# A change to a kernel

A Trainium2 kernel in raw Bass. Each change is traced through the code before it is run; then its result is given, and at the end why.

## The inputs

From the reference program:

~~~python
kernel_name = 'mk_gnn_ffn_d2_gnn_r8_1ed52c'
~~~

The reference program's inputs, by name, type and shape:

~~~text
x: float32 [6250, 256]
src: int32 [106250]
dst: int32 [106250]
edge_weight: float32 [106250]
L0_gnn_W6: float32 [256, 256]
L0_gnn_b6: float32 [256]
L0_gnn_W7: float32 [256, 256]
L0_gnn_b7: float32 [256]
L0_gnn_Wp: float32 [256, 256]
L0_gnn_bp: float32 [256]
L0_ffn_Wr: float32 [256, 8]
L0_ffn_br: float32 [8]
L0_ffn_W1: float32 [8, 256, 512]
L0_ffn_b1: float32 [8, 512]
L0_ffn_W2: float32 [8, 512, 256]
L0_ffn_b2: float32 [8, 256]
L0_ffn_gamma: float32 [256]
L0_ffn_beta: float32 [256]
L1_gnn_W1: float32 [256, 256]
L1_gnn_b1: float32 [256]
L1_gnn_W2: float32 [256, 256]
L1_gnn_b2: float32 [256]
L1_ffn_gate_w: float32 [256, 8]
L1_ffn_gate_b: float32 [8]
L1_ffn_w1: float32 [8, 256, 1024]
L1_ffn_b1: float32 [8, 1024]
L1_ffn_w2: float32 [8, 1024, 256]
L1_ffn_b2: float32 [8, 256]
~~~

## The kernel

This version passes the check below. Parts that the changes do not touch are left out, as marked.

~~~python
import concourse.bass as bass
from concourse import mybir
from contextlib import ExitStack
N = 6250
D = 256
NE = 106250
P = 128
NT = -(-N // P)
NP = NT * P
LAST = N - (NT - 1) * P
U = 7
RL = 4 * U
GROUPS = ((0, 2), (2, 4), (4, 5), (5, 6), (6, 7))
NI = NT // U
KC = D // P
ROW1 = D + 4
Q = 4
RS_ = 8
PX = (NT - 1) * D // (Q * ROW1)
ROUND = RS_ + PX
PXT = -(-PX * Q * ROW1 // D)
# ... lines 22 to 36 left out
BK = 4
EC = NB * P
E0, F0 = 8, 512
E1, F1 = 8, 1024
FC0, FC1 = F0 // P, F1 // P
CAP = -(-(5 * N) // (4 * E1))
RB = -(-CAP // P)
LASTR = CAP - (RB - 1) * P
HALF = (CAP + 1) // 2
DUMP = E1 * CAP
CLEAR = -(-DUMP // (16 * P))
GT = U * P
DG = D + E1
# ... lines 50 to 69 left out
def gnn_ffn(nc, x, src, dst, edge_weight, W6, b6, W7, b7, Wp, bp, Wr, br, W1a, b1a, W2a, b2a, gamma, beta,
# ... lines 71 to 77 left out
    tab1 = nc.dram_tensor("tab1", [NP, ROW1], f32).ap()
# ... lines 79 to 81 left out
    slots_x = nc.dram_tensor("slots_x", [DUMP + NP, ROW1], f32).ap()
# ... lines 83 to 87 left out
    with ctx:
# ... lines 89 to 92 left out
        X = sb("X", [P, NT * D])
        ACC = sb("ACC", [P, (NT + 1) * D])
# ... lines 95 to 99 left out
        XIN = sb("XIN", [P, U * D])
        XT = sb("XT", [P, U * D])
# ... lines 102 to 108 left out
        IDN = sb("IDN", [P, P])
# ... lines 110 to 129 left out
        IDB = sb("IDB", [P, 2 * RB], i32)
# ... lines 131 to 148 left out
        GWS = sb("GWS", [P, KC * E1])
        CNT = sb("CNT", [P, NT])
        FILL = sb("FILL", [P, ROW1])
        GBS = sb("GBS", [P, E1])
        GSUM = sb("GSUM", [P, E1])
        B1S = sb("B1S", [P, 2 * FC0])
        B1L = sb("B1L", [P, E1 * FC1])
        PSA = ctx.enter_context(nc.psum_tensor("PSA", [P, 8 * 512], f32))
        PS = [PSA[:, b * 512:(b + 1) * 512] for b in range(8)]
        def slot_t(u):
            return PS[u % BK][:, 0:D]
        def slot_o(u):
            return PS[BK + u % BK][:, 0:D]
# ... lines 162 to 174 left out
        ROWS = [WORK[:, j * ROW1:(j + 1) * ROW1] for j in range(RS_ * Q)]
        DEGO = WORK[:, 0:RS_ * Q * ROW1].rearrange("p (j w) -> p j w", w=ROW1)
        ROWS_X = [X[:, j * ROW1:(j + 1) * ROW1] for j in range(PX * Q)]
        DEGO_X = X[:, 0:PX * Q * ROW1].rearrange("p (j w) -> p j w", w=ROW1)
        DIB = WORK[:, RS_ * Q * ROW1:RS_ * Q * ROW1 + NPW]
        DIB_END = DIB[:, NP:NPW]
        DEGROW = DIB[0:2, :]
        assert RS_ * Q * ROW1 + NPW <= 14912
# ... lines 183 to 189 left out
        SELD, PLACES = PS[6][:, 0:Q * W], PS[7][:, 0:P]
# ... lines 191 to 201 left out
        HID = [XIN, XT]
# ... lines 203 to 206 left out
        XG = [WORK[:, RS_ * Q * ROW1 + k * D:RS_ * Q * ROW1 + (k + 1) * D] for k in range(2)]
        W1S = WORK[:, 0:2 * KC * F0]
        W2S = WORK[:, 2048:2048 + 2 * FC0 * D]
        XT0 = WORK[:, 4096:4096 + KC * GT]
        H0 = WORK[:, 5888:5888 + 2 * FC0 * GT]
        B2P = ACC[:, 0:2 * D]
        H1 = WORK[:, 0:FC1 * CAP]
        XT1 = WORK[:, 7824:7824 + KC * CAP]
        YS = WORK[:, 9780:9780 + 2 * RB * D]
        W1L = ACC[:, 0:2 * KC * F1]
        W2L = ACC[:, 4096:4096 + 2 * FC1 * D]
        RBF = ACC[:, 8192:8192 + 2 * RB * ROW1]
# ... lines 219 to 221 left out
        WGT = MV[:, 0:2 * RB]
        NX = NT * E1
# ... lines 224 to 227 left out
        NY = E1 * (NT + len(GROUPS))
# ... lines 229 to 232 left out
        RING = [WORK[:, u * ROW1:(u + 1) * ROW1] for u in range(RL)]
        RINGS = WORK[:, 0:RL * ROW1].rearrange("p (u d) -> p u d", d=ROW1)
        assert RL * ROW1 <= 8960
# ... lines 236 to 252 left out
        s_xin, s_xtp, s_xt = sem("tile_in"), sem("tile_transposed"), sem("transposed_tile_copied")
# ... lines 254 to 276 left out
        s_up, s_hid = sem("up_product"), sem("hidden_ready")
# ... lines 278 to 287 left out
        s_lw = [sem(f"expert_loaded_{k}") for k in range(2)]
        s_1t, s_1x, s_1u = sem("rows_transposed"), sem("rows_copied"), sem("up1_product")
        s_1h, s_1d, s_1y = sem("hidden1_ready"), sem("down1_product"), sem("y_taken")
# ... lines 291 to 297 left out
        NU = 2 * FC0 * 2
        NU1 = FC1 * 2
        PARTS = ((0, RB - 1, P), (RB - 1, RB, LASTR))
# ... lines 301 to 318 left out
        def by_expert(v):
            return v.rearrange("p (t e) -> p t e", e=E1)
# ... lines 321 to 333 left out
        def slot_f(t, n):
            return PS[8 - turned(n) + t % turned(n)][:, 0:D]
        def slot_p(t):
            return PS[t % BK][:, 0:D]
        def slot_6(t):
            return PS[t % 3][:, 0:DG]
        def slot_n(n):
            return PS[4 + n % 2][:, 0:D]
        def slot_g(n):
            return PS[6][:, n * E1:(n + 1) * E1]
        def gate_of(j):
            return PS[3]
        def counts_of(v, j):
            first, end = GROUPS[j]
            return v[:, E1 * (U * first + j):E1 * (U * end + j + 1)]
        def slots_of(v, j):
            return counts_of(v, j).rearrange("p (e s) -> p s e", e=E1)
# ... lines 351 to 356 left out
        def slot_d(t):
            return PS[3 + t % 3][:, 0:D]
        @block.sync
        def _(sp):
# ... lines 361 to 396 left out
            sp.dma_start(GBS[:, :], gate_b.rearrange("(a d) -> a d", a=1).to_broadcast([P, E1])).then_inc(s_par, 16)
# ... lines 398 to 406 left out
            sp.dma_start(tab1_v[:, :, D:ROW1], DOX[:, :].rearrange("p (h c) -> p h c", c=4)).then_inc(s_dost, 16)
            sp.wait_ge(s_const, 13)
            for k in range(CLEAR):
                sp.dma_start(slots_x[k * 16 * P:(k + 1) * 16 * P, :].rearrange("(t p) d -> p t d", p=P),
                             FILL[:, :].rearrange("p (a d) -> p a d", a=1).to_broadcast([P, 16, ROW1])).then_inc(s_zf, 16)
            with nc.allow_non_contiguous_dma(reason="8192 elements, once"):
                for e in range(E1):
                    sp.dma_start(B1L[:, e * FC1:(e + 1) * FC1], b1[e].rearrange("(f p) -> p f", p=P))\
# ... lines 415 to 433 left out
            for k, e in enumerate(chosen):
                sp.dma_start(W1S[:, k * KC * F0:(k + 1) * KC * F0].rearrange("p (k f) -> p k f", k=KC),
                             W1a[bass.ds(e, 1), :, :].rearrange("e (k p) f -> p (e k) f", p=P)).then_inc(s_fw, 16)
                with nc.allow_non_contiguous_dma(reason="512 elements, once"):
                    sp.dma_start(B1S[:, k * FC0:(k + 1) * FC0],
                                 b1a[bass.ds(e, 1), :].rearrange("e (f p) -> p (e f)", p=P)).then_inc(s_fw, 16)
            for k, e in enumerate(chosen):
                sp.dma_start(W2S[:, k * FC0 * D:(k + 1) * FC0 * D].rearrange("p (k f) -> p k f", k=FC0),
# ... lines 442 to 450 left out
            def load_expert(e):
                k = e % 2
                sp.dma_start(W1L[:, k * KC * F1:(k + 1) * KC * F1].rearrange("p (k f) -> p k f", k=KC),
                             w1[e].rearrange("(k p) f -> p k f", p=P)).then_inc(s_lw[k], 16)
                sp.dma_start(W2L[:, k * FC1 * D:(k + 1) * FC1 * D].rearrange("p (k f) -> p k f", k=FC1),
                             w2[e].rearrange("(k p) f -> p k f", p=P)).then_inc(s_lw[k], 16)
                sp.dma_start(B2L[k][:, :], b2[e:e + 1, :].to_broadcast([P, D])).then_inc(s_lw[k], 16)
# ... lines 458 to 469 left out
            for e in range(E1):
                k = e % 2
                if e >= 2:
                    sp.wait_ge(s_1y, RB * (e - 1))
                if e:
                    load_expert(e)
                for r0, r1, rows in PARTS:
                    sp.dma_start(RBF[0:rows, (k * RB + r0) * ROW1:(k * RB + r1) * ROW1]
                                 .rearrange("p (r d) -> p r d", d=ROW1),
                                 slots_x[e * CAP + r0 * P:e * CAP + (r1 - 1) * P + rows, :]
                                 .rearrange("(r p) d -> p r d", p=rows)).then_inc(s_lw[k], 16)
        @block.gpsimd
        def _(po):
            for tile, value in ((IDN, 0.0), (ONE, 1.0), (EPSL, EPS_LN), (EPSD, EPS_DEG), (ZERO, 0.0), (VALID, 1.0)):
                po.memset(tile[:, :], value).then_inc(s_const, 1)
            po.memset(FILL[:, 0:D], 0.0).then_inc(s_const, 1)
            po.memset(FILL[:, D:ROW1], float(N)).then_inc(s_const, 1)
# ... lines 487 to 489 left out
            po.affine_select(out=IDN[:, :], in_=IDN[:, :], compare_op=ALU.not_equal, fill=1.0, base=0,
# ... lines 491 to 495 left out
            def gather_edges(layer, tab, width):
                for g in range(NGR):
# ... lines 498 to 507 left out
                    for k, rows in enumerate(rows_of(layer, g)):
                        c = Q * g + k
                        po.indirect_dma_start(
                            out=rows[:, 0:width], out_offset=None, in_=tab[:, :],
# ... lines 512 to 553 left out
            gather_edges(0, tab1, ROW1)
            gather_wide(tab1, ROW1)
# ... lines 556 to 564 left out
            po.iota(E8I.bitcast(i32), pattern=[[0, NT], [1, E1]], base=0, channel_multiplier=0).then_inc(s_nid, 1)
# ... lines 566 to 574 left out
            def tokens(n):
                rows = min(P, CAP - n % RB * P)
                col = n // RB % 2 * RB + n % RB
                return rows, bass.IndirectOffsetOnAxis(ap=IDB[0:rows, col:col + 1].bitcast(u32), axis=0)
            po.wait_ge(s_by, 16 * NI)
            po.wait_ge(s_out, 16 * (NI + 1))
            for n in range(E1 * RB + BEHIND):
                if n < E1 * RB:
                    rows, which = tokens(n)
                    po.wait_ge(s_idb, n // RB + 1)
                    if n >= U:
                        po.wait_ge(s_sum, n - U + 1)
                    po.indirect_dma_start(out=XIN[0:rows, n % U * D:(n % U + 1) * D], out_offset=None,
                                          in_=before_y[:, :], in_offset=which).then_inc(s_xg[n % U], 16)
                if n >= BEHIND:
                    m = n - BEHIND
                    rows, which = tokens(m)
                    col = m // RB % 2 * RB + m % RB
                    po.wait_ge(s_sum, m + 1)
                    po.indirect_dma_start(out=out[:, :], out_offset=which, in_=YS[0:rows, col * D:(col + 1) * D],
                                          in_offset=None, bounds_check=N - 1, oob_is_err=False)\
                        .then_inc(s_ys[m // RB % 2], 16)
            for k in range(2):
                po.wait_ge(s_ys[k], 16 * RB * (E1 // 2))
        @block.tensor
        def _(pe):
# ... lines 601 to 603 left out
            for a, blk in enumerate((E_SF, E_DF, E_W)):
                for k in range(NB):
                    last = pe.transpose(PS[2 * a + k // 4][:, (k % 4) * P:(k % 4 + 1) * P], blk[:, k * P:(k + 1) * P],
                                        IDN[:, :])
                last.then_inc(s_et, 1)
            pe.wait_ge(s_es, 1)
            hsrc = PS[0][0:LOW, 0:HIGH]
# ... lines 611 to 625 left out
            for g in range(NGR):
                k, n = divmod(g, RS_)
# ... lines 628 to 631 left out
                last = degree_sums(PS[1 + k % 4][0:2, n * W:(n + 1) * W], EWO[:, 2 * Q * g:2 * Q * (g + 1)],
# ... lines 633 to 638 left out
            with pe.If(window_count(ENG.PE, NG) > 0):
                with pe.Fori(0, NGR) as g:
                    extra = window_count(ENG.PE, g)
                    with pe.If(extra > 0):
                        with pe.Fori(0, extra):
                            pe.wait_ge(s_dmx, pe.snap(wide))
                            degree_sums(PS[1][0:2, 0:W], EWX, SDG).then_inc(s_dpe, 1)
# ... lines 646 to 652 left out
            def product(chosen, tiles, h):
                for j, rows in enumerate(tiles):
                    last = pe.matmul(PS[h][:, 0:D], chosen[:, j * P:(j + 1) * P], rows[:, 0:D],
                                     start=(j == 0), stop=(j == Q - 1))
                return last
            def turn_node(n):
# ... lines 659 to 662 left out
                for c in range(KC):
                    rows = X[:, n * D + c * P:n * D + (c + 1) * P] if n < NT else \
                        WG[:, (n - NT) * DG + c * P:(n - NT) * DG + (c + 1) * P]
                    last = pe.transpose(slot_n(n)[:, c * P:(c + 1) * P], rows, IDN[:, :])
                last.then_inc(s_lt, 1)
            def gate_node(n):
                if n < NT + KC:
                    pe.wait_ge(s_lc, n + 1)
                for c in range(KC):
                    last = pe.matmul(slot_g(n), XG[n % 2][:, c * P:(c + 1) * P] if n < NT + KC else ONE[:, :],
                                     GWS[:, c * E1:(c + 1) * E1], start=(c == 0), stop=(c == KC - 1))
                last.then_inc(s_gate, 1)
            def gate_step(g):
                n, turn = divmod(g, 3)
# ... lines 677 to 689 left out
                        gate_step(g)
                with pe.If(window_count(ENG.PE, NG) > 0):
                    with pe.Fori(0, NGR) as g:
                        extra = window_count(ENG.PE, g)
                        with pe.If(extra > 0):
                            pe.wait_ge(s_rr, pe.snap(turn))
                            pe.nop()
                            pe.reg_add(turn, turn, 16 * Q)
                            with pe.Fori(0, extra):
                                pe.wait_ge(s_mx, pe.snap(more))
                                product(SELX, ROWS[0:Q], 0).then_inc(s_pe, 1)
                                pe.reg_add(more, more, 1)
                        pe.nop()
                    pe.nop()
                pe.wait_ge(s_sums, layer + 1)
            def turn_sums(t, n):
                if t >= turned(n):
                    pe.wait_ge(s_ft, NT * n + t - turned(n) + 1)
                for c in range(KC):
                    last = pe.transpose(slot_f(t, n)[:, c * P:(c + 1) * P], sums(t)[:, c * P:(c + 1) * P], IDN[:, :])
                last.then_inc(s_tt, 1)
            def tile_products(w, used, taken, n):
                for t in range(BK - 1):
                    turn_sums(t, n)
                for t in range(NT):
                    if t + BK - 1 < NT:
                        turn_sums(t + BK - 1, n)
                    pe.wait_ge(s_ft, NT * n + t + 1)
                    if t >= BK:
                        pe.wait_ge(taken, t - BK + 1)
                    for c in range(KC):
                        last = pe.matmul(slot_p(t), FT[t % BK][:, c * P:(c + 1) * P], w[:, c * D:(c + 1) * D],
                                         start=(c == 0), stop=(c == KC - 1))
                    last.then_inc(used, 1)
            pe.wait_ge(s_span, 1)
            sum_edges(0)
            tile_products(WA, s_u2, s_a2, 0)
            pe.wait_ge(s_a2, NT)
            sum_edges(1)
            def third_up(i):
                pe.wait_ge(s_ft, NT + U * (i + 1))
                for n in range(4 * i, 4 * i + 4):
                    hf, fo = n // 2 % 2, n % 2
                    if n >= 3:
                        pe.wait_ge(s_h7, n - 2)
                    for c in range(KC):
                        last = pe.matmul(PS[n % 3][:, 0:GT // 2], WB[:, c * D + fo * P:c * D + (fo + 1) * P],
                                         SFT[i % 2][:, c * GT + hf * (GT // 2):c * GT + (hf + 1) * (GT // 2)],
                                         start=(c == 0), stop=(c == KC - 1))
                    last.then_inc(s_u3, 1)
            def third_down(i):
                pe.wait_ge(s_h7, 4 * (i + 1))
                for u in range(U):
                    t = U * i + u
                    if t >= 3:
                        pe.wait_ge(s_a3, t - 3 + 1)
                    for c in range(KC):
                        last = pe.matmul(slot_d(t), H7T[i % 2][:, c * GT + u * P:c * GT + (u + 1) * P],
                                         WC[:, c * D:(c + 1) * D], start=(c == 0), stop=(c == KC - 1))
                    last.then_inc(s_d3, 1)
                    if i + 2 < NI:
                        turn_sums(t + 2 * U, 1)
            pe.wait_ge(s_w, 48)
            for t in range(2 * U):
                turn_sums(t, 1)
            third_up(0)
            for i in range(NI):
                if i + 1 < NI:
                    third_up(i + 1)
                third_down(i)
            pe.wait_ge(s_a3, NT)
            pe.wait_ge(s_run, 1)
            for c in range(KC):
                for k in range(2):
                    pe.matmul(PS[5][:, c:c + 1], RUN[k][:, c * P:(c + 1) * P], ONE[:, 0:1], start=(k == 0), stop=False)
                last = pe.matmul(PS[5][:, c:c + 1], ONE[:, :], NEG, start=False, stop=True)
            last.then_inc(s_tot, 1)
            pe.wait_ge(s_par, 144)
            pe.wait_ge(s_mean, 1)
            for c in range(KC):
# ... lines 770 to 785 stand in the diff
                    fe, hf = q // 2, q % 2
                    if q >= 4:
                        pe.wait_ge(s_hid, NU * i + q - 3)
                    for c in range(KC):
                        w = ((fe // FC0) * KC + c) * F0 + (fe % FC0) * P
                        last = pe.matmul(PS[q % 4][:, 0:GT // 2], W1S[:, w:w + P],
                                         XT0[:, c * GT + hf * (GT // 2):c * GT + (hf + 1) * (GT // 2)],
# ... lines 793 to 814 stand in the diff
                down_products(i)
            pe.wait_ge(s_od, NT)
            sum_edges(2)
            pe.wait_ge(s_w2, 64)
            tile_products(WA, s_u5, s_a5, 2)
            pe.wait_ge(s_a5, NT)
            sum_edges(3)
            def positions(j):
                a, b = 0, E1 * (U * (GROUPS[j][1] - GROUPS[j][0]) + 1)
                if j:
                    pe.wait_ge(s_pos, j)
                pe.wait_ge(s_oh, j + 1)
                pe.matmul(gate_of(j)[:, 256:256 + b - a], TRI[:, :], counts_of(OH, j), start=True, stop=False)
                pe.matmul(gate_of(j)[:, 256:256 + b - a], ONE[:, :], counts_of(CUM, j), start=False, stop=True)\
                    .then_inc(s_cum, 1)
            pe.wait_ge(s_lc, NT + KC + 4)
            for t in range(BK - 1):
                turn_sums(t, 3)
            for t in range(NT):
                if t + BK - 1 < NT:
                    turn_sums(t + BK - 1, 3)
                pe.wait_ge(s_ft, NT * 3 + t + 1)
                if t >= 3:
                    pe.wait_ge(s_a6, t - 2)
                for c in range(KC):
                    last = pe.matmul(slot_6(t), FT[t % BK][:, c * P:(c + 1) * P], WG[:, c * DG:(c + 1) * DG],
                                     start=(c == 0), stop=(c == KC - 1))
                last.then_inc(s_u6, 1)
                for j, (i0, i1) in enumerate(GROUPS):
                    if t == U * i1 + 3:
# ... lines 845 to 864 stand in the diff
                    if q >= 4:
                        pe.wait_ge(s_1h, NU1 * e + q - 3)
                    for c in range(KC):
                        w = (k * KC + c) * F1 + f * P
                        last = pe.matmul(PS[q % 4][:, 0:hn], W1L[:, w:w + P],
# ... lines 870 to 886 stand in the diff
            ac.wait_ge(s_pad, 4)
            ac.dma_start(X[:, 0:full * D].rearrange("p (t d) -> p t d", d=D),
                         x[0:full * P, :].rearrange("(t p) d -> p t d", p=P)).then_inc(s_x, 16)
            ac.dma_start(X[0:LAST, full * D:NT * D], x[full * P:N, :]).then_inc(s_x, 16)
            ac.wait_ge(s_const, 13)
            def deviation_of_batch(i, n):
                ac.wait_ge(s_vb, NI * n + i + 1)
                ac.activation(SD[:, U * i:U * (i + 1)].rearrange("p (t a) -> p t a", a=1),
                              MV[:, 2 * U * i:2 * U * (i + 1)].rearrange("p (t c) -> p t c", c=2)[:, :, 1:2],
                              ACT.Sqrt, bias=EPSL[:, :]).then_inc(s_sb, 1)
            def normalise_first(t):
                if t >= 2 * U and t % U == 0:
                    ac.wait_ge(s_stg, t - U)
                ac.activation(stage(t), X[:, t * D:(t + 1) * D], ACT.Identity, bias=NMR[:, t:t + 1],
                              scale=RS[:, t:t + 1]).then_inc(s_put, 1)
            for b in range(NBT):
                ac.wait_ge(s_hs, b + 1)
                if b >= 2:
                    ac.wait_ge(s_hp, b - 1)
                for j in range(HB - PB):
                    k, c = b % 2 * HB + j, HB * b + j
                    last = ac.activation(LOWW[:, k * LOW:(k + 1) * LOW], LO[:, k * LOW:(k + 1) * LOW], ACT.Copy,
                                         scale=EW[:, c:c + 1])
                last.then_inc(s_hw, 1)
                i, step = divmod(b - FIRST - LAP, LAP)
                if step == 0 and 0 <= i < NI:
                    deviation_of_batch(i, 0)
                i, step = divmod(b - FIRST - LAP - 4, LAP)
                if 0 <= i < NI and step < U:
                    if not step:
                        ac.wait_ge(s_nmx, i + 1)
                    normalise_first(U * i + step)
            ac.wait_ge(s_metad, 32)
            ac.wait_ge(s_hp, NBT)
            ac.activation(ACC[:, 3 * SET:(NT + 1) * D], ZERO[:, :].to_broadcast([P, (NT + 1) * D - 3 * SET]), ACT.Copy)\
                .then_inc(s_sz, 1)
            def roots(g):
                h = slice(Q * (g % 4), Q * (g % 4 + 1))
                ac.wait_ge(s_prd, g + 1)
                ac.activation(DRT[:, h], PRD[:, h], ACT.Sqrt, bias=EPSD[:, :]).then_inc(s_dr, 1)
            def scale_selection(g):
                ac.wait_ge(s_nm, g + 1)
                for j in range(Q):
                    part = SEL[g % NS][:, j * P:(j + 1) * P]
                    last = ac.activation(part, part, ACT.Copy, scale=NRM[:, Q * g + j:Q * g + j + 1])
                last.then_inc(s_scl, 1)
            def copy_turned(into, t, n):
                ac.wait_ge(s_tt, NT * n + t + 1)
                ac.activation(into, by_block(slot_f(t, n)), ACT.Copy).then_inc(s_ft, 1)
            for g in range(3):
                roots(g)
            for g in range(2):
                scale_selection(g)
            for g in range(NGR):
                if g + 3 < NGR:
                    roots(g + 3)
                if g + 2 < NGR:
                    scale_selection(g + 2)
            turn = ac.alloc_register("wide_turn")
            ac.reg_mov(turn, 1)
            with ac.If(window_count(ENG.Activation, NG) > 0):
                with ac.Fori(0, NGR) as g:
                    with ac.If(window_count(ENG.Activation, g) > 0):
                        ac.wait_ge(s_rp, ac.snap(turn))
                        ac.activation(DRT[:, 0:Q], PRD[:, 0:Q], ACT.Sqrt, bias=EPSD[:, :]).then_inc(s_rs, 1)
                        ac.reg_add(turn, turn, 1)
                    ac.nop()
                ac.nop()
            ac.wait_ge(s_cnt, 1)
            ac.activation(DINV[:, :], CNT[:, :], ACT.Sqrt).then_inc(s_root, 1)
            for m in range(NT + BK - 1):
                if m < NT:
                    if m >= BK:
                        ac.wait_ge(s_u2, m - BK + 1)
                    copy_turned(by_block(FT[m % BK]), m, 0)
                t = m - BK + 1
                if t < 0:
                    continue
                i = t // U
                ac.wait_ge(s_a2, t + 1)
# ... lines 967 to 977 left out
            for n in range(4 * NI):
# ... lines 979 to 982 left out
                ac.activation(H7T[i % 2][:, fo * GT + hf * (GT // 2):fo * GT + (hf + 1) * (GT // 2)],
                              PS[n % 3][:, 0:GT // 2], ACT.Relu, bias=B7C[:, fo:fo + 1]).then_inc(s_h7, 1)
# ... lines 985 to 996 left out
            def copy_rows(i):
                for u in range(U):
                    t = U * i + u
                    ac.wait_ge(s_xtp, t + 1)
                    ac.activation(by_block(XT0)[:, :, u * P:(u + 1) * P], by_block(slot_t(t)), ACT.Copy)\
                        .then_inc(s_xt, 1)
            def gelus(i):
                for q in range(NU):
                    fe, hf = q // 2, q % 2
                    ac.wait_ge(s_up, NU * i + q + 1)
                    ac.activation(H0[:, fe * GT + hf * (GT // 2):fe * GT + (hf + 1) * (GT // 2)],
                                  PS[q % 4][:, 0:GT // 2], ACT.Gelu, bias=B1S[:, fe:fe + 1]).then_inc(s_hid, 1)
# ... lines 1009 to 1028 left out
            def lengths(i):
                for u in range(U):
                    t = U * i + u
                    ac.wait_ge(s_a5, t + 1)
                    last = ac.activation(TU[:, u * D:(u + 1) * D], HID[i % 2][:, u * D:(u + 1) * D], ACT.Square,
# ... lines 1034 to 1037 left out
            def stage_scaled(i):
                ac.wait_ge(s_nrv, i + 1)
                for u in range(U):
                    t = U * i + u
                    ac.activation(sums(t), HID[i % 2][:, u * D:(u + 1) * D], ACT.Copy, scale=NRV[:, t:t + 1])\
# ... lines 1043 to 1061 left out
            def exponents(j):
                a, b = U * GROUPS[j][0] * E1, U * GROUPS[j][1] * E1
# ... lines 1064 to 1071 left out
            ac.activation(LG, PS[6][:, 0:NX], ACT.Copy).then_inc(s_lc, 1)
# ... lines 1073 to 1086 left out
            for e in range(E1):
                for r in range(RB):
                    ac.wait_ge(s_1t, RB * e + r + 1)
                    if e and r == 0:
                        ac.wait_ge(s_1u, NU1 * e)
                    rows = min(P, CAP - r * P)
                    ac.activation(by_block(XT1)[:, :, r * P:r * P + rows],
                                  by_block(PS[r % BK][:, 0:D])[:, :, 0:rows], ACT.Copy)\
                        .then_inc(s_1x, 1)
                if e:
                    ac.wait_ge(s_1d, RB * e)
                else:
                    ac.wait_ge(s_b1, 16 * E1)
                for q in range(NU1):
                    f, h0, hn = q // 2, (q % 2) * HALF, (HALF, CAP - HALF)[q % 2]
                    ac.wait_ge(s_1u, NU1 * e + q + 1)
                    ac.activation(H1[:, f * CAP + h0:f * CAP + h0 + hn],
                                  PS[q % 4][:, 0:hn], ACT.Relu, bias=B1L[:, e * FC1 + f:e * FC1 + f + 1])\
                        .then_inc(s_1h, 1)
        @block.vector
        def _(ve):
# ... lines 1108 to 1139 left out
            for a, (into, n) in enumerate(((SRC, 1), (DST, 2), (EW, 3))):
                ve.wait_ge(s_et, n)
                ve.tensor_copy(into[:, 0:4 * P], PS[2 * a][:, :])
                last = ve.tensor_copy(into[:, 4 * P:NB * P], PS[2 * a + 1][:, 0:(NB - 4) * P])
# ... lines 1144 to 1179 left out
            for b in range(NBT):
# ... lines 1181 to 1194 left out
                i, turn = divmod(b - FIRST - LAP - 2, LAP)
# ... lines 1196 to 1198 left out
            ve.tensor_copy(DOX[:, :].rearrange("p (h c) -> p h c", c=4)[:, :, 0:1],
                           PS[0][0:LOW, 0:HIGH].rearrange("p (h a) -> p h a", a=1)).then_inc(s_deg, 1)
# ... lines 1201 to 1273 left out
            def add_half(h, upper, spot):
                half = slice(P // 2, P) if upper else slice(0, P // 2)
                rows = ACC[half, bass.ds(spot, D)]
                return ve.tensor_tensor(rows, rows, PS[h][half, 0:D], ALU.add)
# ... lines 1278 to 1429 left out
            def wide_degrees():
                with ve.If(window_count(ENG.DVE, NG) > 0):
                    with ve.Fori(0, NGR) as g:
                        extra = window_count(ENG.DVE, g)
                        with ve.If(extra > 0):
# ... lines 1435 to 1437 left out
                            with ve.Fori(0, extra) as e:
# ... lines 1439 to 1443 left out
                                chained(add_degrees(PS[1][0:2, 0:W], a_node(base + W * e + W)))
# ... lines 1445 to 1449 left out
            for g in range(NGR):
                k, n = divmod(g, RS_)
# ... lines 1452 to 1456 left out
                add_degrees(PS[1 + k % 4][0:2, n * W:(n + 1) * W], window_of(g)).then_inc(s_da, 1)
# ... lines 1458 to 1524 left out
            for t in range(NT):
                i, u = divmod(t, U)
# ... lines 1527 to 1555 left out
            ve.tensor_scalar(MNT[:, :], PS[5][:, 0:KC], 1.0 / N, None, ALU.mult).then_inc(s_mean, 1)
# ... lines 1557 to 1570 left out
            step(ve.tensor_tensor(row(16, E0), PS[6][0:1, 0:E0], row(8, E0), ALU.add))
# ... lines 1572 to 1577 left out
            step(ve.tensor_scalar(row(72, E0), row(64, E0), float(CAP), 1.0, ALU.mult, ALU.min))
# ... lines 1579 to 1597 left out
            def feed(i):
                for u in range(U):
                    t = U * i + u
                    ve.tensor_scalar(slot(HID[i % 2], u), X[:, t * D:(t + 1) * D], MV[:, 2 * t:2 * t + 1],
                                     RS[:, t:t + 1], ALU.subtract, ALU.mult).then_inc(s_xin, 1)
# ... lines 1603 to 1611 left out
            step(ve.tensor_copy(WAB[:, :], PS[7][:, 0:2]))
            settle()
            ve.wait_ge(s_fl, 64)
            for k in range(2):
                w2s = W2S[:, k * FC0 * D:(k + 1) * FC0 * D]
# ... lines 1617 to 1622 left out
            def add_biases(i):
                ve.wait_ge(s_xtp, U * (i + 1))
                y, x7 = (v.rearrange("p (u d) -> p u d", d=D) for v in (HID[i % 2][:, :], X[:, U * i * D:U * (i + 1) * D]))
# ... lines 1626 to 1629 left out
            def take(i, u0, u1):
                for u in range(u0, u1):
                    t = U * i + u
                    y = slot(HID[i % 2], u)
# ... lines 1634 to 1640 left out
            def finish(i, n, u0, u1):
                ve.wait_ge(s_d7, n)
                step(ve.reciprocal(R7[:, u0:u1], NR7[:, u0:u1]))
                for u in range(u0, u1):
                    y = slot(HID[i % 2], u)
# ... lines 1646 to 1648 left out
                for u in range(u0, u1):
                    x_t = X[:, (U * i + u) * D:(U * i + u + 1) * D]
                    last = ve.scalar_tensor_tensor(x_t, slot(HID[i % 2], u), R7[:, u:u + 1], x_t, ALU.mult, ALU.add)
# ... lines 1652 to 1702 left out
            def hidden(t):
# ... lines 1704 to 1707 left out
                ve.scalar_tensor_tensor(slot(HID[i % 2], u), slot_p(t), DINV[:, t:t + 1], BA[:, :],
# ... lines 1709 to 1727 left out
            def prepare_gating(g):
# ... lines 1729 to 1737 left out
                for k in range(2):
                    ends = RESET[k][:, 0:E1 * (U * (k + 1) + 1)].rearrange("p (e s) -> p s e", e=E1)[:, 0:1, :]
                    step(ve.memset(ends, 0.0))
                settle()
                step(ve.tensor_scalar(PA, E8, -1.0, float(E1), ALU.mult, ALU.add))
# ... lines 1743 to 1747 left out
            def by_tile(v, t0, t1):
                return v[:, t0 * E1:t1 * E1].rearrange("p (t e) -> p t e", e=E1)
            def spread(v, t0, t1):
                return v[:, t0:t1].rearrange("p (t a) -> p t a", a=1).to_broadcast([P, t1 - t0, E1])
            def choose(j):
# ... lines 1753 to 1755 left out
                sums_8, bias_8 = (v[:, :].rearrange("p (a e) -> p a e", a=1).to_broadcast([P, t1 - t0, E1])
# ... lines 1757 to 1773 left out
                step(ve.tensor_scalar(IXF[:, t0:t1], IXF[:, t0:t1], -1.0, float(E1), ALU.mult, ALU.add))
# ... lines 1775 to 1780 left out
                ve.tensor_tensor_scan(counts_of(CUM, j), RESET[(t1 - t0) // U - 1][:, 0:E1 * (t1 - t0 + 1)],
                                      counts_of(OH, j), 0.0, ALU.mult, ALU.add).then_inc(s_oh, 1)
            def place_tokens(j):
# ... lines 1784 to 1789 left out
                ve.tensor_tensor(counts_of(CU, j), gate_of(j)[:, 256:256 + E1 * (t1 - t0 + 1)],
# ... lines 1791 to 1798 left out
                step(ve.tensor_scalar(KEP[:, tk], POS[:, tk], float(CAP), None, ALU.is_le))
                step(ve.scalar_tensor_tensor(SLT[:, tk], IXF[:, tk], float(CAP), POS[:, tk], ALU.mult, ALU.add))
# ... lines 1801 to 1827 left out
            for t in range(NT):
                i, u = divmod(t, U)
# ... lines 1830 to 1832 left out
                x_t, lg_t = X[:, t * D:(t + 1) * D], LG[:, t * E1:(t + 1) * E1]
# ... lines 1834 to 1857 left out
            def tokens_of(e):
                k = e % 2
                ve.wait_ge(s_lw[k], 80 * (e // 2 + 1))
                if e >= 2:
                    ve.wait_ge(s_ys[k], 16 * RB * (e // 2))
                blocks = RBF[:, k * RB * ROW1:(k + 1) * RB * ROW1].rearrange("p (r d) -> p r d", d=ROW1)
                for into, c in ((IDB, D), (WGT, D + 1)):
                    col = into[:, k * RB:(k + 1) * RB].rearrange("p (r a) -> p r a", a=1)
                    for r0, r1, rows in PARTS:
                        last = ve.tensor_copy(col[0:rows, r0:r1, :], blocks[0:rows, r0:r1, c:c + 1])
                last.then_inc(s_idb, 1)
            for e in range(E1):
                k = e % 2
                tokens_of(e)
                for r in range(RB):
                    n = e * RB + r
                    rows, col = min(P, CAP - r * P), k * RB + r
                    y, v, c, o = (a[0:rows] for a in (YS[:, col * D:(col + 1) * D], YV[n % 2], YC[n % 2], YE[n % 2]))
                    ve.wait_ge(s_1d, n + 1)
                    ve.tensor_tensor(y, PS[BK + r % BK][0:rows, 0:D], B2L[k][0:rows, :], ALU.add).then_inc(s_1y, 1)
                    ve.wait_ge(s_idb, e + 1)
                    ve.wait_ge(s_1y, n + 1)
                    step(ve.tensor_scalar(v, y, WGT[0:rows, col:col + 1], None, ALU.mult))
# ... lines 1881 to 1883 left out
                    step(ve.tensor_scalar(YM[0:rows], v, 0.0, 0.0, ALU.mult, ALU.is_equal))
# ... lines 1885 to 1887 left out
                    step(ve.copy_predicated(c, YM[0:rows], v))
                    settle()
                    ve.wait_ge(s_xg[n % U], 16 * (n // U + 1))
                    ve.tensor_tensor(y, XIN[0:rows, n % U * D:(n % U + 1) * D], c, ALU.add).then_inc(s_sum, 1)
# ... lines 1892 to 1910 left out
~~~

## The check

Each version is built for the chip and then run in the instruction-level simulator with its race detector on. The run must end, and the outputs must be finite and agree with the reference within bounds. A version can fail by a data race, a semaphore race, a deadlock, NaN or inf, wrong values, a read of memory that it has not written, or a refusal by the build. The simulator fills memory that was never written with NaN and refuses most reads of bytes that still belong to an earlier tile. The race detector takes semaphore waits and drains, with what follows from them, as order. Queue order serves between TensorE's matmuls and transposes, except in the row-tile case below; on another engine it does not order a compute instruction's write after an earlier compute instruction's read, whatever the distance. It also counts as data races, when nothing orders them, two engines on one PSUM bank and 32-partition quadrant, reads included; two matmuls from different row tiles of one tiling mode into one bank and quadrant; and two Pool instructions in which different Q7 cores both read or both write the same 16 partitions, the cores being counted from each operand's start partition. A wait on an engine's compute instruction covers its earlier compute instructions. Most reads of SBUF or PSUM bytes last written under another tensor's name are refused, padding included.

## Change 1, to the kernel above

~~~diff
--- before.py
+++ after.py
@@ -770,16 +770,15 @@
                 last = pe.matmul(PS[6][0:1, 0:E0], MNT[:, c:c + 1], WRS[:, c * E0:(c + 1) * E0],
                                  start=(c == 0), stop=(c == KC - 1))
             last.then_inc(s_rl, 1)
-            def turn_rows(i):
-                for u in range(U):
-                    t = U * i + u
-                    pe.wait_ge(s_xin, t + 1)
-                    if t >= BK:
-                        pe.wait_ge(s_xt, t - BK + 1)
-                    for c in range(KC):
-                        last = pe.transpose(slot_t(t)[:, c * P:(c + 1) * P],
-                                            HID[i % 2][:, u * D + c * P:u * D + (c + 1) * P], IDN[:, :])
-                    last.then_inc(s_xtp, 1)
+            def turn_row(t):
+                i, u = divmod(t, U)
+                pe.wait_ge(s_xin, t + 1)
+                if t >= BK:
+                    pe.wait_ge(s_xt, t - BK + 1)
+                for c in range(KC):
+                    last = pe.transpose(slot_t(t)[:, c * P:(c + 1) * P],
+                                        HID[i % 2][:, u * D + c * P:u * D + (c + 1) * P], IDN[:, :])
+                last.then_inc(s_xtp, 1)
             def up_products(i):
                 pe.wait_ge(s_xt, U * (i + 1))
                 for q in range(NU):
@@ -793,22 +792,28 @@
                                          start=(c == 0), stop=(c == KC - 1))
                     last.then_inc(s_up, 1)
             def down_products(i):
-                pe.wait_ge(s_hid, NU * (i + 1))
+                pe.wait_ge(s_hid, NU * (i + 1) - 2)
                 for u in range(U):
                     t = U * i + u
+                    if u == 1:
+                        pe.wait_ge(s_hid, NU * (i + 1))
                     if t >= BK:
                         pe.wait_ge(s_od, t - BK + 1)
                     for fe in range(2 * FC0):
+                        if not u and fe == 2 * FC0 - 1:
+                            pe.wait_ge(s_hid, NU * (i + 1) - 1)
                         last = pe.matmul(slot_o(t), H0[:, fe * GT + u * P:fe * GT + (u + 1) * P],
                                          W2S[:, fe * D:(fe + 1) * D], start=(fe == 0), stop=(fe == 2 * FC0 - 1))
                     last.then_inc(s_mm, 1)
-            turn_rows(0)
+                    if i + 1 < NI:
+                        for v in ((), (0, 1), (2,), (3,), (4,), (5, 6), ())[u]:
+                            turn_row(U * (i + 1) + v)
+            for t in range(U):
+                turn_row(t)
             pe.wait_ge(s_wab, 1)
             pe.matmul(PS[7][:, 0:2], ONE[0:1, :], SM[0:1, 120:122], start=True, stop=True).then_inc(s_wabp, 1)
             pe.wait_ge(s_fw, 64)
             for i in range(NI):
-                if i:
-                    turn_rows(i)
                 up_products(i)
                 if not i:
                     pe.wait_ge(s_fws, 1)
@@ -845,20 +850,20 @@
                         positions(j)
             positions(len(GROUPS) - 1)
             pe.wait_ge(s_a6, NT)
+            def turn_block(e, r):
+                k, rows = e % 2, min(P, CAP - r * P)
+                if r >= BK:
+                    pe.wait_ge(s_1x, RB * e + r - BK + 1)
+                for c in range(KC):
+                    last = pe.transpose(PS[r % BK][:, c * P:c * P + rows],
+                                        RBF[0:rows, (k * RB + r) * ROW1 + c * P:(k * RB + r) * ROW1 + (c + 1) * P],
+                                        IDN[0:rows, 0:rows])
+                last.then_inc(s_1t, 1)
+            pe.wait_ge(s_lw[0], 80)
+            for r in range(RB):
+                turn_block(0, r)
             for e in range(E1):
                 k = e % 2
-                pe.wait_ge(s_lw[k], 80 * (e // 2 + 1))
-                if e:
-                    pe.wait_ge(s_1h, NU1 * e)
-                for r in range(RB):
-                    rows = min(P, CAP - r * P)
-                    if r >= BK:
-                        pe.wait_ge(s_1x, RB * e + r - BK + 1)
-                    for c in range(KC):
-                        last = pe.transpose(PS[r % BK][:, c * P:c * P + rows],
-                                            RBF[0:rows, (k * RB + r) * ROW1 + c * P:(k * RB + r) * ROW1 + (c + 1) * P],
-                                            IDN[0:rows, 0:rows])
-                    last.then_inc(s_1t, 1)
                 pe.wait_ge(s_1x, RB * (e + 1))
                 for q in range(NU1):
                     f, h0, hn = q // 2, (q % 2) * HALF, (HALF, CAP - HALF)[q % 2]
@@ -870,17 +875,26 @@
                                          XT1[:, c * CAP + h0:c * CAP + h0 + hn],
                                          start=(c == 0), stop=(c == KC - 1))
                     last.then_inc(s_1u, 1)
-                pe.wait_ge(s_1h, NU1 * (e + 1))
+                pe.wait_ge(s_1h, NU1 * (e + 1) - 2)
                 for r in range(RB):
                     rows = min(P, CAP - r * P)
+                    if r == 1:
+                        pe.wait_ge(s_1h, NU1 * (e + 1))
                     if e or r >= BK:
                         pe.wait_ge(s_1y, RB * e + r - BK + 1)
                     for f in range(FC1):
+                        if not r and f == FC1 - 1:
+                            pe.wait_ge(s_1h, NU1 * (e + 1) - 1)
                         last = pe.matmul(PS[BK + r % BK][0:rows, 0:D],
                                          H1[:, f * CAP + r * P:f * CAP + r * P + rows],
                                          W2L[:, (k * FC1 + f) * D:(k * FC1 + f + 1) * D],
                                          start=(f == 0), stop=(f == FC1 - 1))
                     last.then_inc(s_1d, 1)
+                    if not r and e + 1 < E1:
+                        pe.wait_ge(s_lw[1 - k], 80 * ((e + 1) // 2 + 1))
+                    for v in range(r + 1 if r else 0, min(r + 2, RB)):
+                        if e + 1 < E1:
+                            turn_block(e + 1, v)
         @block.scalar
         def _(ac):
             full = NT - 1
~~~

### Trace

1. Hunks in order.
 a. `turn_rows(i)` becomes `turn_row(t)`: same transposes, HID into `slot_t(t)` (banks 0-3), semaphores `s_xin`, `s_xt`, `s_xtp`.
 b. `down_products(i)`: the `s_hid` wait is split into three. After tile u it turns some rows of batch i+1. Batch 0 is turned before the loop, and `if i: turn_rows(i)` goes.
 c. Expert stage: `turn_block(e, r)` is defined. Expert 0's blocks are turned before the loop. The waits on `s_lw[k]` and on `s_1h` at `NU1 * e` go from the loop head.
 d. Down loop of expert e: `s_1h` is waited for in three steps. `s_lw[1 - k]` is waited for after r=0, and blocks of e+1 are turned in between (banks 0-3).

2. Constants: NT=49, U=7, NI=7, CAP=977, RB=8, HALF=489, KC=2, FC0=4, FC1=8, NU=16, NU1=16, GT=896, BK=4.

3. Do the split hidden waits cover what u=0 reads? Tile u=0 reads `H0[:, fe * GT:fe * GT + 128]`, which lies in half 0 (columns 0-447), written by q=2fe. The first wait, 16(i+1)-2, covers q=0..13, so fe=0..6 (q=0..12) are ready. At fe=7 the wait for 16(i+1)-1 covers q=14. The outstanding q=15 writes columns 448-895 of fe=7, disjoint from columns 0-127. From u=1 the full count holds, so u=3, which crosses column 448, is safe. The waits precede the reads.

4. Is every row turned exactly once? The tuple gives (), 0 1, 2, 3, 4, 5 6, (): seven rows, in order. With i=0, t runs 7..13; with i=5, 42..48; with i=6, `i + 1 < NI` stops it. Including the first loop, `s_xtp` ends at 49 as before.

5. Do the early transposes hit banks that ScalarE still reads? Up product q lies in `PS[q % 4]`, and the last four (12-15) in banks 0-3. No row is turned at u=0. At u=1 the full `s_hid` has already been waited for, so every GELU read is complete. Next, `if t >= BK: pe.wait_ge(s_xt, t - BK + 1)`: t=7 needs 4 and t=11 needs 8, that is, tile 7 copied out of bank 3 before tile 11 uses it. Later, `up_products(i+1)` waits for `s_xt` at 7(i+2), so all copies have left banks 0-3. Down products use banks 4-7, disjoint. This closes for banks.

6. XT0 has one buffer. Can `copy_rows(i+1)` overwrite it while `up_products(i)` reads? The copy waits for `s_xtp`, whose increment sits on a transpose issued after those products. The Trainium skill (TensorE) states that MATMULs start and complete in program order, and a transpose is a MATMUL, so this covers the earlier reads. H0 is next written by GELUs of batch i+1, which wait for `s_up` from products issued after the down products of batch i. Both are ordered.

7. HID: turning reads `HID[(i+1) % 2]`, produced by `feed`, under `s_xin` at t+1. `add_biases` waits for `s_xtp` at 7(i+1) before it acts on HID, so a later overwrite follows the reads.

8. Could the earlier demand for feed(i+1) close a cycle? After u=1 of batch i, TensorE needs `s_xin` of tile 7(i+1). VectorE must issue feed(i+1) without needing tiles of batch i beyond u=1. HID has two buffers, which suits feeding a batch ahead. The VectorE lines that order feed, take and finish (1652-1702) are left out, as is ScalarE's order of `copy_rows`, `gelus` and the roots. At v=4 (u=4) TensorE needs `s_xt` of 7(i+1)+1, hence that ScalarE gets to `copy_rows(i+1)` without waiting for the end of batch i. No printed line makes either wait backwards. This remains the uncertain place.

9. Expert stage, H1 reads. Block r=0 reads columns 0-127 of each f, in half 0 (0-488), written by q=2f. The count 16(e+1)-2 covers q up to 13, so f=0..6; f=7 waits for -1, which covers q=14. The remaining q=15 writes from column 489. Block r=3 crosses 489 and comes after the full wait at r=1. Ready in each case.

10. Expert stage, turning order. At r=0, `range(0, 2)` gives v=0 and 1; r=1 gives 2; r=6 gives 7; r=7 gives `range(8, 8)`, empty. Eight blocks. At r=0 the full `s_1h` is not yet waited for: is a bank still being read? The count 16(e+1)-1 covers q up to 14, and only q=15, in bank 3, is open. Blocks 0 and 1 use banks 0 and 1 (last q 12 and 13). Block 2 comes after the full wait. Blocks 4-7 wait for `s_1x` at 8(e+1)+v-3, so block v-4 has left the bank. Safe.

11. XT1: ScalarE, before copying block 0 of e+1, has `ac.wait_ge(s_1u, NU1 * e)` for its own e, so the up products that read XT1 are done. Its H1 writes for e+1 wait for `s_1d` at 8(e+1). The ScalarE loop copies all eight blocks before that `s_1d` wait, so TensorE's wait at block 7, `s_1x` of 8(e+1)+4, is met without the down products still to come. No cycle.

12. Loads: `s_lw[1 - k]` at 80((e+1)//2+1) is 3+2 DMAs of 16 per expert; e=0 asks 80 on semaphore 1, e=1 asks 160 on semaphore 0, e=6 asks 320 on semaphore 1. Each is the full count. SP issues e+1's loads after `s_1y` at 8e, all of expert e-1, whose down products TensorE has already issued; VectorE needs only gathers and scatters to finish them. No cycle. The wait also covers W1L, W2L and B2L of e+1. RBF's half is refilled for e+3 after expert e+1's y is taken, which follows its transposes.

13. The last block: `rows` is 81, `RBF[0:81]`, `IDN[0:81, 0:81]`, output `c * P:c * P + 81` in bank 3, the shapes of the removed loop. The copy takes columns 0-80 only. Start partitions are 0 throughout, so no new row tile appears. Before the first block of expert 0, `s_a6` at NT and `s_lw[0]` at 80 are waited for, as in the removed code. Nothing new is read unwritten.

14. Weighing: banks, counts and buffers close. The riskiest new access is the turning of blocks 0 and 1 at r=0 before the last ReLU is done, closed by `pe.wait_ge(s_1h, NU1 * (e + 1) - 1)` with q=15 in bank 3. The residual risk is the unprinted order of feed and copies in step 8, which would be a deadlock. The forecast is that the check is passed.

Verdict before the run: it passes the check (chance of passing: 77 in 100).

### Result

The version passed the check. It also gave the right result on a Trainium2 chip.

## Why change 1 passed

A near version failed with a data race:

~~~text
PsumBankConflict: PSUM bank conflict (core 0): Activation READ(PSA) and the earlier PE WRITE(PSA) both use PSUM bank 3, partitions 0-31, and nothing orders them: the earlier instruction is PE instruction #3862 and engine Activation is only synchronized with PE instructions through #3852.
Prior Instruction I-18509 :  PE Matmult out=[dt.float32@PSA_set+1664:[[4096, 128], [1, 128]]] in=[dt.float32@IDN_set:[[128, 128], [1, 128]], dt.float32@XT_set+128:[[1792, 128], [1, 128]]] start_tensor_calc=True stop_tensor_calc=True is_transpose=True tile_size=(128, 128) tile_position=(0, 0)  update:S[tile_transposed]++1
[cut]
~~~

From that version to this one:

~~~diff
--- before.py
+++ after.py
@@ -806,6 +806,6 @@
                                          W2S[:, fe * D:(fe + 1) * D], start=(fe == 0), stop=(fe == 2 * FC0 - 1))
                     last.then_inc(s_mm, 1)
-                    for v in range(u + 1 if u else 0, min(u + 2, U)):
-                        if i + 1 < NI:
+                    if i + 1 < NI:
+                        for v in ((), (0, 1), (2,), (3,), (4,), (5, 6), ())[u]:
                             turn_row(U * (i + 1) + v)
             for t in range(U):
~~~

The tightest place is the first transposes of batch i+1 during the down products of batch i. Both `slot_t(t)` and the up products, which GELU reads from `PS[q % 4]`, use banks 0-3. At u=0 only `NU * (i + 1) - 1` GELUs are sure to be done, so q=15 may still be reading bank 3.

This version turns nothing at u=0: the tuple starts with `()`. From u=1 `pe.wait_ge(s_hid, NU * (i + 1))` has passed, so every GELU read precedes the transposes.

The near version's `range(u + 1 if u else 0, min(u + 2, U))` turned v=0 and 1 at u=0. Its message fits tile 7: `PSA_set+1664` is 3·512+128, bank 3, second block, and `XT_set+128` is row u=0 of `HID[1]`; 7 % 4 = 3. The ScalarE reader is not named; it is likely GELU q=15 of batch 0. Tile 7's `s_xt` wait for 4 says nothing about it.

The deciding rule, two engines on one bank and quadrant with no order, is stated by the check and by the Trainium skill's PSUM page.

In the expert stage, blocks 0 and 1 do turn at r=0, but `PS[r % BK]` fixes them in banks 0 and 1, whose last ReLU reads, q=12 and 13, are already covered.

The trace in hindsight. The forecast was right. Step 5 decided it: no row turned at u=0, and the full `s_hid` count before u=1. Step 10 did the same for the expert stage with bank numbers. Step 14 ranked the expert blocks at r=0 as riskiest; the near version's run shows the row stage breaking, a place that step 5 had closed. Step 8 rested on left-out lines, the VectorE order of feed, take and finish and the ScalarE order of `copy_rows` and `gelus`; the pass settles that doubt, since the run ended without a deadlock. Step 7 leaned on `add_biases`, whose body is partly left out; the pass reports no race there.

To carry over. When transposes for the next batch are moved into a loop whose wait has been split, compute the PSUM bank of each moved transpose and check it against the bank of every read that the partial count leaves open. A bank that rotates with the tile number (`t % BK`, seven tiles a batch) can hit the open one where a bank fixed by the block number does not.
